# A change to a kernel

A Trainium2 kernel in raw Bass. Each change is traced through the code before it is run; then its result is given, and at the end why.

## The inputs

From the reference program:

~~~python
kernel_name = 'mk_decoder_postln_d1_seqx_r4_ef0be5'
~~~

The reference program's inputs, by name, type and shape:

~~~text
x: float32 [4, 512, 256]
ctx_768: float32 [4, 64, 192]
L0_attn_Wq: float32 [256, 256]
L0_attn_bq: float32 [256]
L0_attn_Wk: float32 [256, 256]
L0_attn_bk: float32 [256]
L0_attn_Wv: float32 [256, 256]
L0_attn_bv: float32 [256]
L0_attn_Wo: float32 [256, 256]
L0_attn_bo: float32 [256]
L0_xattn_w_q: float32 [256, 1024]
L0_xattn_w_k: float32 [192, 1024]
L0_xattn_w_v: float32 [192, 1024]
L0_xattn_w_out: float32 [1024, 256]
L0_xattn_b_out: float32 [256]
L0_ffn_Wg: float32 [8, 256]
L0_ffn_W1: float32 [8, 256, 1024]
L0_ffn_b1: float32 [8, 1024]
L0_ffn_W2: float32 [8, 1024, 256]
L0_ffn_b2: float32 [8, 256]
~~~

## The kernel

This version passes the check below. Parts that the changes do not touch are left out, as marked.

~~~python
import concourse.bass as bass
from concourse import mybir
from contextlib import ExitStack
F32 = mybir.dt.float32
F16 = mybir.dt.float16
I32 = mybir.dt.int32
U32 = mybir.dt.uint32
ALU = mybir.AluOpType
ACT = mybir.ActivationFunctionType
AX = mybir.AxisListType
NB, S, D = 4, 512, 256
T = NB * S
NQ = S // 128
NT = T // 128
DC = D // 128
H, HD = 16, 16
PAIRS = H // 2
GROUPS = H // 4
XH, XD, KV, DCOND = 16, 64, 64, 192
XA = XH * XD
NE, FF = 8, 1024
FM = FF // 128
SLOTS = 256
HALVES = SLOTS // 128
BLOCKS = (2 * T + NE * 127) // 128
TWO = (2 * T) // SLOTS
TILES = BLOCKS - TWO
ALONE = [3 * k + 2 for k in range(TILES - TWO - 1)] + [TILES - 1]
WORK = [TWO + ALONE.index(n) if n in ALONE else n - sum(k < n for k in ALONE) for n in range(TILES)]
assert sorted(WORK) == list(range(TILES))
def blocks_of(n):
    u = WORK[n]
    return (2 * u, 2 * u + 1) if u < TWO else (TWO + u,)
def width(n):
    return 128 * len(blocks_of(n))
def blocks_upto(n):
    return 16 * sum(len(blocks_of(m)) for m in range(n % 2, n + 1, 2))
EPS = 1e-5
WS = 64.0
XS = 16.0
QS = 4.0
NEG = -60000.0
STACK = 3 * HD
ROWS = 64
def max_items():
    items = []
    for t in range(NQ):
        pairs = max(1, 512 // (128 * (t + 1)))
        if PAIRS % pairs:
            pairs = 1
        items += [(t, p, pairs) for p in range(0, PAIRS, pairs)]
    return items
MAXES = max_items()
SIDES = ("even", "odd")
SCORES = [((0, 0, 0),), ((1, 0, 0),), ((0, 1, 0), (0, 3, 384)), ((1, 1, 0), (1, 3, 384)), ((0, 2, 0), (1, 2, 256))]
ITEMS = len(SCORES)
SUMS = [((0, 0, 0, 0), (0, 1, 1, 0)), ((1, 0, 2, 0), (1, 1, 3, 0), (3, 0, 2, 384), (3, 1, 3, 384)),
        ((2, 0, 4, 0), (2, 1, 4, 256))]
LAST_OF_SUM = (1, 3, 4)
RING = 4
STAGE = GROUPS * ITEMS
EARLY = (NB - 1) * NQ // 2
PIECES = [(kind, n) for n in range(2 * NB) for kind in ("A", "VW")]
M_KINDS = ("xT", "mT", "ct", "cx", "o", "xa", "O", "rt", "lg", "m", "S", "T")
R_KINDS = ("s", "st", "q", "v", "cT", "W", "kv", "A", "VW", "idle")
BANKS = {**dict.fromkeys(M_KINDS, ("M", 3)), **dict.fromkeys(R_KINDS, ("R", 2))}
FREED = {"xT": "xT.l", "ct": "ct.n", "cx": "cx.l", "o": "o.d", "xa": "xa.l", "O": "O.d", "rt": "rt.l", "lg": "lg.l",
         "W": "W.l", "kv": "kv.l", "VW": "VW.l", "T": "T.l", "cT": "cT.l"}
def freed(kind, *who):
    if kind == "S":
        return ("S.c" if who[1] // 2 == NQ - 1 else "S.d", *who)
    return (FREED.get(kind, kind), *who)
ORDER = """
# ... lines 74 to 115 left out
rt.l:5:0 vw:3:0 xa:3:0 xa.l:3:0 xa:3:1 xa.l:3:1 lg:5:0 ax:3:0 S:3:0 S.d:3:0 S:3:1 S.d:3:1 xe:3:0 lg.l:5:0 S:3:2 xs:3:0
S.d:3:2 S:3:3 xp:3:0 T:3:0 S.d:3:3 T.l:3:0 T:3:1 T.l:3:1 xe:3:1 S:3:4 xs:3:1 S.d:3:4 xp:3:1 S:3:5 S.d:3:5 O:3:0 xe:3:2
idle:207:3 S:3:6 O.d:3:0 T:3:2 S.c:3:6 xs:3:2 T.l:3:2 xp:3:2 T:3:3 S:3:7 T.l:3:3 S.c:3:7 S.m:3:3 S.p:3:3 O:3:1 O.d:3:1
r:3:2 T:3:4 T.l:3:4 T:3:5 T.l:3:5 idle:221:3 xe:3:3 xs:3:3 n:3:2 O:3:2 idle:228:3 O.d:3:2 xp:3:3 T:3:6 T.l:3:6 T:3:7
T.l:3:7 O:3:3 O.d:3:3 r:3:3 n:3:3
"""
def steps_of(text):
    parts = [word.split(":") for word in text.split()]
    return [(kind, int(b), int(n)) for kind, b, n in parts]
STEPS = steps_of(ORDER)
PLACE = {step: k for k, step in enumerate(STEPS)}
assert len(PLACE) == len(STEPS)
def twins(step):
    return [(side, *step[1:]) for side in SIDES] if step[0] == "m" else [step]
class Slots:
    def __init__(self, kinds, banks, full, empty):
        self.banks, self.full, self.empty = banks, full, empty
        self.uses = [use for step in STEPS if step[0] in kinds for use in twins(step)]
        self.place = {use: n for n, use in enumerate(self.uses)}
    def at(self, *step):
        use, k = self.place[step], len(self.banks)
        return use % k, use // k
class Tally:
    def __init__(self, *kinds):
        self.place = {step: n + 1 for n, step in enumerate(step for step in STEPS if step[0] in kinds)}
    def upto(self, *step):
        return self.place[step]
def flat(ap):
    return ap.rearrange("p a b -> p (a b)")
def positive(eng, sem, value):
    if not isinstance(value, int) or value > 0:
        eng.wait_ge(sem, value)
def three(nc, out, left, right, n):
    for k in range(n):
        for m, (a, b) in enumerate(((0, 0), (0, 1), (1, 0))):
            last = nc.tensor.matmul(out, left(a, k), right(b, k), start=(k == 0 and m == 0),
                                    stop=(k == n - 1 and m == 2))
    return last
def score_maxima(nc, k, banks, n, qs, ks):
    t, p0, pairs = MAXES[n]
    wide = 128 * (t + 1)
# ... lines 157 to 168 left out
def reduce_maxima(nc, rowmax, bank, n, par):
    t, p0, pairs = MAXES[n]
    wide = 128 * (t + 1)
    return nc.vector.tensor_reduce(rowmax[:, t, par * PAIRS + p0:par * PAIRS + p0 + pairs],
                                   bank[:, 0:pairs * wide].rearrange("p (n w) -> p n w", n=pairs), AX.X, ALU.max)
def attention_block(nc, ctx, dram, keep):
    def sb(name, shape, dt=F32):
        return ctx.enter_context(nc.sbuf_tensor(name, shape, dt))
    def sem(name):
        return ctx.enter_context(nc.semaphore(name))
    ident, ident16, causal = keep["ident"], keep["ident16"], keep["causal"]
    x2_all, wg, logits = keep["x2_all"], keep["wg"], keep["logits"]
    stamp, squares, pads = sb("stamp", [128, 2, 2, 128], F16), sb("squares", [128, 32]), sb("pads", [128, 1])
    power = sb("power", [128, 2 * NQ])
    x_tok = sb("x_tok", [128, NQ, D])
# ... lines 184 to 200 left out
    KT = NB * KV // 128
    with ExitStack() as early_only:
        def weight(name, shape, dt=F32):
            return early_only.enter_context(nc.sbuf_tensor(name, shape, dt))
# ... lines 205 to 230 left out
    R = [ctx.enter_context(nc.psum_tensor(f"R{i}", [128, 2, 512], F32)) for i in range(2)]
    MB = [ctx.enter_context(nc.psum_tensor(f"M{i}", [128, 512], F32)) for i in range(3)]
    PV = ctx.enter_context(nc.psum_tensor("PV", [128, 512], F32))
# ... lines 234 to 245 left out
    const_step, consts, stack_set, aug_set, pad_set, diag_set, bias_done = (
        sem("const_step"), sem("consts"), sem("stack_set"), sem("aug_set"), sem("pad_set"), sem("diag_set"),
        sem("bias_done"))
# ... lines 249 to 262 left out
    def kinds_of(x, hl):
        parts = ((0, 0, 1), (0, 1, 0))[x]
        at = [m for m in range(3) if parts[m] == hl]
        step = at[1] - at[0] if len(at) > 1 else 1
        return stamp[:, x, hl, :].rearrange("p (r e) -> p r e", r=2)[:, :, 0:STACK].rearrange(
            "p r (d m) -> p r d m", m=3)[:, :, :, at[0]:at[-1] + 1:step], len(at)
    def fold_done(eng):
        for n in range(2):
            eng.wait_ge(staged[n], len(PIECES) // 2 * 32)
    def freed_slot(eng, slots, *step):
        slot, value = slots.at(*step)
        eng.wait_ge(slots.empty[slot], value + 1)
    def filled(eng, slots, *step):
        slot, value = slots.at(*step)
        eng.wait_ge(slots.full[slot], value + 1)
        return slots.banks[slot], slots.empty[slot]
    def piece(row, par):
        return row.rearrange("p (b x r k) -> p r x b k", b=NB, r=2, x=2)[:, par, :, :, :]
    def diagonal(n, hl, par):
        rows, pairs = slice(64 * par, 64 * par + 64), slice(n % 2 * 4, n % 2 * 4 + 4)
        return rows, v_diag[rows, hl, pairs, :, par, :].rearrange("p k b n -> p (k b) n")
    def half_of(n, hl):
        return pT[:, n // 2 % 2, hl, n % 2 * 4:n % 2 * 4 + 4, :].rearrange("p k q -> p (k q)")
    def sums_before(use):
        return use // ITEMS * len(SUMS) + [k for k in range(len(SUMS)) if use % ITEMS <= LAST_OF_SUM[k]][0] + 1
    def keys(n, hl):
        return k_all[:, hl, n * 4:n * 4 + 4, :].rearrange("p k n -> p (k n)")
    block = ctx.enter_context(nc.Block())
    @block.sync
    def _(sp):
        def tokens(b, dst, done):
            sp.dma_start(dst[:, :, :], dram["x"][b * S:b * S + S, :]
                         .rearrange("(t p) d -> p t d", p=128)).then_inc(done, 16)
# ... lines 296 to 315 left out
        for kind, b, n in STEPS:
# ... lines 317 to 356 left out
            elif kind == "A.s":
# ... lines 358 to 363 left out
                for hl in range(2):
                    sp.dma_start(dst[:, hl, :, :], src[:, hl, :, :]).then_inc(staged[use % 2], 16)
            elif kind == "VW.s":
                use = use_of["VW", b]
# ... lines 368 to 372 left out
                for hl in range(2):
                    sp.dma_start(dst[:, hl, :, :], src[:, hl, :, :]).then_inc(staged[use % 2], 16)
            elif kind == "ax":
                if b == 0:
# ... lines 377 to 390 left out
    def _(pool):
        P = nc.gpsimd
        P.memset(ident[:, :], 0.0).then_inc(const_step, 1)
        P.memset(causal[:, :], 0.0).then_inc(const_step, 1)
        pool.wait_ge(const_step, 2)
        P.affine_select(out=ident[:, :], in_=ident[:, :], compare_op=ALU.not_equal, fill=1.0, base=0,
                        pattern=[[-1, 128]], channel_multiplier=1).then_inc(const_step, 1)
        P.affine_select(out=causal[:, :], in_=causal[:, :], compare_op=ALU.is_ge, fill=NEG, base=0,
                        pattern=[[-1, 128]], channel_multiplier=1).then_inc(const_step, 1)
        pool.wait_ge(const_step, 4)
        P.tensor_copy(ident16[:, :], ident[:, :]).then_inc(consts, 1)
        P.memset(stamp[:, :, :, :], 0.0).then_inc(stamp_clear, 1)
        P.memset(v_aug[:, 0, :, :, :], 1.0).then_inc(aug_set, 1)
# ... lines 404 to 406 left out
        for hl in range(2):
            P.memset(v_diag[:, hl, :, :, :, :].rearrange("p k b r n -> p (k b r n)"), 0.0).then_inc(diag_set, 1)
        P.memset(power[:, 0:NQ], EPS).then_inc(const_step, 1)
        P.memset(power[:, NQ:], -0.5).then_inc(const_step, 1)
        pool.wait_ge(const_step, 6)
        pool.wait_ge(aug_set, 2)
        pool.wait_ge(stack_set, 2)
        for kind, b, n in STEPS:
# ... lines 415 to 471 left out
    def _(act):
        A = nc.scalar
        def hi(out, slots, bank_of, scale, *step):
            bank, _ = filled(act, slots, *step)
            A.activation(out, bank_of(bank), ACT.Copy, scale=scale).then_inc(hi_done, 1)
        for kind, b, n in STEPS:
# ... lines 478 to 533 left out
            elif kind == "wg":
                act.wait_ge(wg_in, 16)
                A.activation(wg[:, 0, :, :], wg_f[:, :, :], ACT.Copy, scale=WS).then_inc(wg_hi, 1)
            elif kind in ("A", "VW"):
                use = use_of[kind, b]
# ... lines 539 to 587 left out
    def _(dve):
        V = nc.vector
        count = [0]
        def after(ins):
            count[0] += 1
            ins.then_inc(dve_step, 1)
            dve.wait_ge(dve_step, count[0])
        def lo(out, slots, bank_of, high, scale, *step):
            slot, _ = slots.at(*step)
            dve.wait_ge(hi_done, his.upto(*step))
            V.scalar_tensor_tensor(out, bank_of(slots.banks[slot]), scale, high, ALU.mult, ALU.subtract
                                   ).then_inc(slots.empty[slot], 1)
        def moments(n, buf):
            tiles = range(n % 2 * 2, n % 2 * 2 + 2)
            for t in tiles:
                last = V.bn_stats(stats[:, n // 2 * NQ + t, :], buf[:, t, :])
            after(last)
            dve.sem_inc(stats_seen, 1)
            for t in tiles:
                last = V.bn_aggr(meanvar[:, n // 2 * NQ + t, :], stats[:, n // 2 * NQ + t, :])
            last.then_inc(var_done, 1)
        dve.wait_ge(consts, 1)
        V.tensor_reduce(squares[:, :], ident[:, :].rearrange("p (j e) -> p e j", e=32), AX.X, ALU.add
                        ).then_inc(squares_sum, 1)
# ... lines 612 to 620 left out
        dve.wait_ge(b_in, 2 * 16)
        V.tensor_scalar(qk_bias[:, 0, :], qk_bias[:, 0, :], QS * HD ** -0.5, None, ALU.mult).then_inc(bias_done, 1)
        V.tensor_scalar(qk_bias[:, 1, :], qk_bias[:, 1, :], QS, None, ALU.mult).then_inc(bias_done, 1)
        for kind, b, n in STEPS:
            if kind == "xT.l":
                lo(xT[:, 1, n, :], g, lambda bank: bank[:, :], xT[:, 0, n, :], XS, "xT", b, n)
            elif kind == "wh" and n == 1:
                part = slice(2 * b, 2 * b + 2)
                dve.wait_ge(w_hi, b + 1)
                V.scalar_tensor_tensor(w_hl[:, 1, part, :, :].rearrange("p w c n -> p (w c n)"),
                                       w_f[:, part, :, :].rearrange("p w c n -> p (w c n)"), WS,
                                       w_hl[:, 0, part, :, :].rearrange("p w c n -> p (w c n)"),
                                       ALU.mult, ALU.subtract).then_inc(w_lo, 1)
            elif kind == "ql" and b == 0:
                freed_slot(dve, r, "q", b, n)
                V.tensor_tensor(qk[:, 1, 2 * n:2 * n + 2, :], (qf, first_k)[n][:, :, :], qk[:, 0, 2 * n:2 * n + 2, :],
                                ALU.subtract).then_inc(qlo_done, 1)
            elif kind == "W.l":
                rows = slice(b * 4, b * 4 + 4)
                lo(wqT[:, 1, rows, :].rearrange("p k n -> p (k n)"), r, lambda bank: flat(bank[:, :, :]),
                   wqT[:, 0, rows, :].rearrange("p k n -> p (k n)"), WS, "W", b, n)
            elif kind == "kv.l":
                if b < 2:
                    lo(keys(b, 1), r, lambda bank: flat(bank[:, :, :]), keys(b, 0), 1.0 / WS, "kv", b, n)
                else:
                    slot, _ = r.at("kv", b, n)
                    dve.wait_ge(hi_done, his.upto("kv", b, n))
                    for par in range(2):
                        rows, out = diagonal(b, 1, par)
# ... lines 650 to 658 left out
            elif kind == "wo.l":
                dve.wait_ge(wout_hi, 1)
                V.scalar_tensor_tensor(wout[:, 1, :, :].rearrange("p k n -> p (k n)"), flat(wout_f[:, :, :]), WS,
                                       wout[:, 0, :, :].rearrange("p k n -> p (k n)"),
                                       ALU.mult, ALU.subtract).then_inc(wout_lo, 1)
            elif kind == "wg.l":
                dve.wait_ge(wg_hi, 1)
                V.scalar_tensor_tensor(wg[:, 1, :, :], wg_f[:, :, :], WS, wg[:, 0, :, :], ALU.mult,
                                       ALU.subtract).then_inc(wg_lo, 1)
            elif kind == "VW.l":
                use = use_of["VW", b]
# ... lines 670 to 706 left out
            elif kind == "S.d":
# ... lines 708 to 711 left out
                V.tensor_tensor(e_x[:, t, n % 2 * 512:n % 2 * 512 + 512].rearrange("p (h k) -> p h k", k=KV), s3,
                                xmax[:, t, heads].unsqueeze(2).to_broadcast([128, XH // 2, KV]),
                                ALU.subtract).then_inc(empty, 1)
            elif kind == "S.m":
                for half in range(2):
                    freed_slot(dve, g, "S", b, 2 * n + half)
                V.tensor_reduce(xmax[:, n, :], e_x[:, n, :].rearrange("p (h k) -> p h k", h=XH), AX.X,
                                ALU.max).then_inc(xmax_done, 1)
            elif kind == "xs":
                dve.wait_ge(e_exp, b * NQ + n + 1)
# ... lines 722 to 736 left out
            elif kind == "rt.l":
# ... lines 738 to 740 left out
                after(V.tensor_scalar(high, both, XS, None, ALU.mult))
                V.scalar_tensor_tensor(low, both, XS, high, ALU.mult, ALU.subtract).then_inc(empty, 1)
            elif kind == "lg.l":
                bank, empty = filled(dve, g, "lg", b, n)
                V.tensor_scalar(logits[:, b * 2 * NE:(b + 1) * 2 * NE], bank[:, 0:2 * NE],
                                1.0 / (WS * XS), None, ALU.mult).then_inc(empty, 1)
    @block.tensor
    def _(pe):
        M = nc.tensor
        def opened(slots, *step):
            slot, value = slots.at(*step)
            positive(pe, slots.empty[slot], value)
            return slots.banks[slot], slots.full[slot]
        def transposed(src, kind, b, c):
            bank, full = opened(g, kind, b, c)
            for t in range(NQ):
                last = M.transpose(bank[:, t * 128:t * 128 + 128], src[:, t, c * 128:c * 128 + 128], ident[:, :])
            last.then_inc(full, 1)
        pe.wait_ge(consts, 1)
        for kind, b, n in STEPS:
            if kind == "xT":
# ... lines 762 to 971 left out
def expert_block(nc, ctx, dram, keep):
    ident, ident16, z = keep["ident"], keep["ident16"], keep["x2_all"]
    def sb(name, shape, dt=F32):
        return ctx.enter_context(nc.sbuf_tensor(name, shape, dt))
    def sem(name):
        return ctx.enter_context(nc.semaphore(name))
    before = sb("before", [128, 128], F16)
    ones16 = sb("ones16", [128, 128], F16)
    iota_e = sb("iota_e", [128, NE])
    iota_s = sb("iota_s", [128, 2, NE])
    iota_t = sb("iota_t", [128, 2, TILES + 1])
    iota_u = sb("iota_u", [128, 2, TILES + 1], I32)
    iota_h = sb("iota_h", [128, BLOCKS])
    wg, logits = keep["wg"], keep["logits"]
    top = sb("top", [128, NT, 8])
    topi = sb("topi", [128, NT, 8], U32)
    topf = sb("topf", [128, NT, 2])
    gap = sb("gap", [128, NT])
    table = sb("table", [128, 1])
    gate = sb("gate", [128, 2, NT])
    hot = sb("hot", [128, 2, NT, NE])
    hot16 = sb("hot16", [128, NT, NE], F16)
    run = sb("run", [128, 2, NT, NE])
    fits = sb("fits", [128, 2, NE, NE])
    tiles_e = sb("tiles_e", [128, 2, NE])
    upto = sb("upto", [128, 2, 2, NE])
    ahead = sb("ahead", [128, 2, NE])
    edge = sb("edge", [128, NE])
    jump = sb("jump", [128, NE])
    past = sb("past", [128, NT, NE])
# ... lines 1002 to 1007 left out
    row_f = sb("row_f", [128, 2, NT])
    iota_i = sb("iota_i", [128, 128], I32)
    iota_r = sb("iota_r", [128, 128], F16)
# ... lines 1011 to 1014 left out
    in_row = sb("in_row", [128, 2 * NT, 128], F16)
    in_half = sb("in_half", [128, 2, 2 * NT, BLOCKS], F16)
    src_f = sb("src_f", [128, BLOCKS])
    dst_f = sb("dst_f", [128, BLOCKS])
    spare_f = sb("spare_f", [128, BLOCKS])
    src = sb("src", [128, BLOCKS], I32)
# ... lines 1021 to 1047 left out
    HB = [ctx.enter_context(nc.psum_tensor(f"HB{i}", [128, 2, SLOTS], F32)) for i in range(4)]
    YB = [ctx.enter_context(nc.psum_tensor(f"YB{i}", [128, 2, D], F32)) for i in range(2)]
    XBS = [ctx.enter_context(nc.psum_tensor(f"XB{i}", [128, DC, SLOTS], F32)) for i in range(2)]
    LATE = NT // 2 - EARLY
    slot_map = YB[0][:, :, 0:BLOCKS]
    LB, rank, total = HB[2][:, 0, 0:LATE * 2 * NE], HB[3][:, 0, 0:128], HB[3][:, 0, 128:256]
    b1B = HB[3][:, 1, 0:FM * TILES].rearrange("p (m n) -> p m n", n=TILES)
    const_step, consts, rt_step, ranks = sem("ec_step"), sem("ec_done"), sem("rt_step"), sem("ranks")
    gap_done, gexp_done, slot_done, eid_done, b1_in = (
        sem("gap_done"), sem("gexp_done"), sem("slot_done"), sem("eid_done"), sem("b1_in"))
    x_stored, placed, mapped, src_done, dst_done = (
        sem("x_stored"), sem("placed"), sem("mapped"), sem("src_done"), sem("dst_done"))
# ... lines 1060 to 1079 left out
    def is_int(n, *values):
        return n in values
    def following(n, j, q):
        return n + 1, j + q, 1 - q
    def turned(k):
        return HB[k][:, :, :].rearrange("p m s -> p (m s)")[0:NE, :]
    def biases(k):
        return ((XBS[0], XBS[1]), (YB[0], YB[1]), (HB[0], HB[1]), (HB[2], HB[3]))[k]
    block = ctx.enter_context(nc.Block())
    @block.sync
    def _(sp):
        sp.dma_start(b1r[:, :], dram["b1"]).then_inc(b1_in, 16)
        sp.dma_start(b2[:, :], dram["b2"]).then_inc(b2_in, 16)
        for k in range(NT // NQ):
            sp.dma_start(dram["xs"][k * S:(k + 1) * S, :].rearrange("(t p) d -> p t d", p=128),
                         z[:, k * NQ:(k + 1) * NQ, :]).then_inc(x_stored, 16)
        sp.wait_ge(eid_done, 1)
        def owner(n):
            return nc.sync.value_load(eid[0:1, WORK[n]:WORK[n] + 1], min_val=0, max_val=NE - 1)
        def load_w1(n):
            e = owner(n)
            if n >= 2:
                sp.wait_ge(w1_split, n - 1)
            sp.dma_start(w1f[:, n % 2, :, :], dram["W1"][bass.ds(e * D, D), :]
                         .rearrange("(c p) f -> p c f", p=128)).then_inc(w1_in[n % 2], 16)
        def load_w2(n):
            e = owner(n)
            if n >= 2:
                sp.wait_ge(w2_split, n - 1)
            sp.dma_start(w2f[:, n % 2, :, :], dram["W2"][bass.ds(e * FF, FF), :]
                         .rearrange("(m p) d -> p m d", p=128)).then_inc(w2_in[n % 2], 16)
        for n in range(2):
            load_w1(n)
            load_w2(n)
        for n in range(2):
            sp.wait_ge(xg_in[n], blocks_upto(n))
        load_w1(2)
        for n in range(2, TILES):
            if n + 1 < TILES:
                load_w1(n + 1)
            load_w2(n)
        sp.wait_ge(y_out[0], blocks_upto(TILES - 1))
        sp.wait_ge(y_out[1], blocks_upto(TILES - 2))
        for k in range(NT // NQ):
            for c in range(2):
                sp.dma_start(parts[:, k * NQ:(k + 1) * NQ, c, :], dram["ys"][c * T + k * S:c * T + (k + 1) * S, :]
                             .rearrange("(t p) d -> p t d", p=128)).then_inc(parts_in[k], 16)
        for k in range(NT // NQ):
            sp.wait_ge(z_done, k + 1)
            sp.dma_start(dram["out"][k * S:(k + 1) * S, :].rearrange("(t p) d -> p t d", p=128),
                         z[:, k * NQ:(k + 1) * NQ, :]).then_inc(stored, 16)
        sp.wait_ge(stored, NT // NQ * 16)
    @block.gpsimd
    def _(pool):
        P = nc.gpsimd
        P.memset(before[:, :], 0.0).then_inc(const_step, 1)
        P.memset(ones16[:, :], 1.0).then_inc(const_step, 1)
        P.iota(topi[:, 0, :], pattern=[[1, NE]], base=0, channel_multiplier=0).then_inc(const_step, 1)
        for k, (one, two) in enumerate((((1, 0), ([[1, (TILES + 1 - TWO) // 2], [0, 2]], TWO)),
                                        ((-2, BLOCKS - 2), ([[-1, TILES + 1 - TWO]], TILES - 1 - TWO)))):
            P.iota(iota_u[:, k, 0:TWO], pattern=[[one[0], TWO]], base=one[1],
                   channel_multiplier=0).then_inc(const_step, 1)
            P.iota(iota_u[:, k, TWO:], pattern=two[0], base=two[1] if k else TWO,
                   channel_multiplier=0).then_inc(const_step, 1)
        P.memset(power[:, 0:NQ], EPS).then_inc(const_step, 1)
        P.memset(power[:, NQ:2 * NQ], -0.5).then_inc(const_step, 1)
        P.memset(power[:, 2 * NQ:], -1.0).then_inc(const_step, 1)
        P.iota(iota_i[:, :], pattern=[[1, 128]], base=0, channel_multiplier=0).then_inc(const_step, 1)
        P.iota(token_i[:, :], pattern=[[128, NT]], base=0, channel_multiplier=1).then_inc(const_step, 1)
        P.iota(own_i[:, :], pattern=[[128, BLOCKS]], base=0, channel_multiplier=1).then_inc(const_step, 1)
        pool.wait_ge(const_step, 13)
        P.affine_select(out=before[:, :], in_=before[:, :], compare_op=ALU.is_ge, fill=1.0, base=0,
                        pattern=[[-1, 128]], channel_multiplier=1).then_inc(consts, 1)
        P.tensor_copy(iota_e[:, :], topi[:, 0, :]).then_inc(consts, 1)
        P.tensor_copy(iota_t[:, :, :], iota_u[:, :, :]).then_inc(consts, 1)
        P.tensor_copy(iota_r[:, :], iota_i[:, :]).then_inc(consts, 1)
        P.tensor_copy(token_f[:, 1, :], token_i[:, :]).then_inc(consts, 1)
        P.tensor_copy(own_f[:, :], own_i[:, :]).then_inc(consts, 1)
        P.tensor_copy(iota_h[:, :], iota_i[:, 0:BLOCKS]).then_inc(consts, 1)
        pool.wait_ge(consts, 7)
        P.tensor_scalar(token_f[:, 0, :], token_f[:, 1, :], 0.5, None, ALU.mult).then_inc(consts, 1)
        pool.wait_ge(consts, 8)
        pool.wait_ge(halves_found, 1)
        for c in range(2):
# ... lines 1164 to 1168 left out
        def gather(n):
            if n >= 2:
                pool.wait_ge(xt_full, n - 1)
            for t, at in enumerate(blocks_of(n)):
                pool.indirect_dma_start(out=xg[:, n % 2, t, :], out_offset=None, in_=dram["xs"],
                                        in_offset=bass.IndirectOffsetOnAxis(src[:, at:at + 1], 0)
                                        ).then_inc(xg_in[n % 2], 16)
        def scatter(n):
            pool.wait_ge(y_done, n + 1)
            for t, at in enumerate(blocks_of(n)):
                pool.indirect_dma_start(out=dram["ys"], in_=y[:, n % 2, t, :], in_offset=None,
                                        out_offset=bass.IndirectOffsetOnAxis(dst[:, at:at + 1], 0)
                                        ).then_inc(y_out[n % 2], 16)
        pool.wait_ge(src_done, 1)
        for n in range(4):
            gather(n)
# ... lines 1185 to 1196 left out
        def add_part(k):
            rows = slice(k * NQ, (k + 1) * NQ)
            pool.wait_ge(bias_added, 2 * k + 2)
            pool.wait_ge(part_done, k)
            P.tensor_tensor(z[:, rows, :], z[:, rows, :], parts[:, rows, 1, :], ALU.add).then_inc(part_added, 1)
        def root(k):
            pool.wait_ge(var_done, k + 1)
            P.tensor_tensor(rstd[:, k % 2, :], meanvar[:, k % 2, :, 1], power[:, 0:NQ], ALU.add).then_inc(pool_step, 1)
            pool.wait_ge(pool_step, 3 * k + 1)
            P.tensor_tensor(rstd[:, k % 2, :], rstd[:, k % 2, :], power[:, NQ:2 * NQ], ALU.pow).then_inc(pool_step, 1)
            pool.wait_ge(pool_step, 3 * k + 2)
            P.tensor_tensor(shift[:, k % 2, :], rstd[:, k % 2, :], meanvar[:, k % 2, :, 0], ALU.mult).then_inc(pool_step, 1)
            pool.wait_ge(pool_step, 3 * k + 3)
            P.tensor_tensor(shift[:, k % 2, :], shift[:, k % 2, :], power[:, 2 * NQ:], ALU.mult).then_inc(rstd_done, 1)
# ... lines 1211 to 1215 left out
    def _(act):
        A = nc.scalar
# ... lines 1218 to 1223 left out
        A.activation(gate[:, 1, :], gap[:, :], ACT.Exp).then_inc(gexp_done, 1)
        act.wait_ge(consts, 7)
        A.activation(table[:, :], iota_e[:, 0:1], ACT.Gelu)
        def x_high(n, q):
            act.wait_ge(xt_full, n + 1)
            A.activation(xT[:, q, 0:DC, 0:width(n)], XBS[q][:, :, 0:width(n)], ACT.Copy, scale=XS).then_inc(xt_hi, 1)
        def w1_high(n, j, q):
            act.wait_ge(w1_in[q], j * 16 + 16)
            if not is_int(n, 0, 1):
                act.wait_ge(h_full, 4 * n - 4)
            A.activation(w1[:, q, 0, :, :].rearrange("p c f -> p (c f)"),
                         w1f[:, q, :, :].rearrange("p c f -> p (c f)"), ACT.Copy, scale=WS).then_inc(w1_hi, 1)
        def output(n):
            q, size = n % 2, len(blocks_of(n))
            if n >= 2:
                act.wait_ge(y_out[q], blocks_upto(n - 2))
            act.wait_ge(y_full, n + 1)
            A.activation(y[:, q, 0:size, :], YB[q][:, 0:size, :], ACT.Copy, scale=1.0 / (WS * XS)).then_inc(y_done, 1)
        def w2_high(n, j, q):
            act.wait_ge(w2_in[q], j * 16 + 16)
            if not is_int(n, 0, 1):
                act.wait_ge(y_full, n - 1)
            A.activation(w2[:, q, 0, :, :].rearrange("p m d -> p (m d)"),
                         w2f[:, q, :, :].rearrange("p m d -> p (m d)"), ACT.Copy, scale=WS).then_inc(w2_hi, 1)
# ... lines 1248 to 1276 left out
        def weigh(k):
            act.wait_ge(parts_in[k], 2 * 16)
            for t in range(k * NQ, (k + 1) * NQ):
                last = A.activation(parts[:, t, 1, :], parts[:, t, 1, :], ACT.Copy, scale=gate[:, 1, t:t + 1])
            last.then_inc(part_done, 1)
        def normalize(k):
            act.wait_ge(rstd_done, k + 1)
            for t in range(k * NQ, (k + 1) * NQ):
                last = A.activation(z[:, t, :], z[:, t, :], ACT.Identity, bias=shift[:, k % 2, t % NQ:t % NQ + 1],
                                    scale=rstd[:, k % 2, t % NQ:t % NQ + 1])
            last.then_inc(z_done, 1)
# ... lines 1288 to 1295 left out
    def _(dve):
        V = nc.vector
        count = [0]
        def after(ins):
            count[0] += 1
            ins.then_inc(rt_step, 1)
            dve.wait_ge(rt_step, count[0])
        def wide(ap, *shape):
            return ap.to_broadcast([128, *shape])
        for n in range(LATE):
            dve.wait_ge(lt_hi, n + 1)
            V.scalar_tensor_tensor(xT[:, n % 2, DC:, :], XBS[n % 2][:, :, :], XS, xT[:, n % 2, 0:DC, :],
                                   ALU.mult, ALU.subtract).then_inc(lt_lo, 1)
        dve.wait_ge(lg_done, LATE)
        after(V.tensor_scalar(logits[:, EARLY * 2 * NE:], LB, 1.0 / (WS * XS), None, ALU.mult))
        dve.wait_ge(consts, 7)
        for t in range(NT):
            last = V.max(top[:, t, :], logits[:, t * NE:t * NE + NE])
        after(last)
        V.tensor_tensor(gap[:, :], top[:, :, 1], top[:, :, 0], ALU.subtract).then_inc(gap_done, 1)
        for t in range(NT):
            last = V.max_index(topi[:, t, :], top[:, t, :], logits[:, t * NE:t * NE + NE])
        after(last)
        after(V.tensor_copy(topf[:, :, :], topi[:, :, 0:2]))
# ... lines 1320 to 1322 left out
        after(last)
        V.tensor_tensor(hot16[:, :, :], hot[:, 0, :, :], hot[:, 1, :, :], ALU.add).then_inc(hot_done, 1)
        V.tensor_scalar(iota_s[:, 0, :], iota_e[:, :], float(SLOTS), 128.0, ALU.mult, ALU.add)
        V.tensor_scalar(iota_s[:, 1, :], iota_e[:, :], float(SLOTS), None, ALU.mult)
        dve.wait_ge(ranks, 1)
        after(V.tensor_copy(run[:, 0, :, :], total.rearrange("p (t e) -> p t e", e=NE)))
        cur = 0
        for k in (1, 2, 4, 8):
            V.tensor_copy(run[:, 1 - cur, 0:k, :], run[:, cur, 0:k, :])
            after(V.tensor_tensor(run[:, 1 - cur, k:, :], run[:, cur, k:, :], run[:, cur, 0:NT - k, :], ALU.add))
            cur = 1 - cur
        after(V.tensor_tensor(fits[:, :, :, :], wide(run[:, cur, NT - 1, :].unsqueeze(1).unsqueeze(3), 2, NE, NE),
                              wide(iota_s[:, :, :].unsqueeze(2), 2, NE, NE), ALU.is_gt))
        after(V.tensor_reduce(tiles_e[:, :, :], fits[:, :, :, :], AX.X, ALU.add))
        after(V.tensor_tensor(tiles_e[:, 1, :], tiles_e[:, 1, :], tiles_e[:, 0, :], ALU.subtract))
        after(V.tensor_copy(upto[:, 0, :, :], tiles_e[:, :, :]))
        at = 0
# ... lines 1340 to 1349 left out
        after(V.tensor_tensor(eid_c[:, :], eid_p[:, 0, :], eid_p[:, 1, :], ALU.add))
        V.tensor_scalar(eid[:, :], eid_c[:, :], NE - 1.0, None, ALU.min).then_inc(eid_done, 1)
        V.tensor_scalar(own_e[:, :], eid_c[0:NE, :], token_f[0:NE, 1, 0:1], None, ALU.is_equal).then_inc(own_done, 1)
        V.tensor_tensor(ahead[:, :, :], upto[:, at, :, :], tiles_e[:, :, :], ALU.subtract)
        V.tensor_scalar(edge[:, :], tiles_e[:, 0, :], float(SLOTS), None, ALU.mult)
        after(V.tensor_tensor(run[:, 1 - cur, :, :], run[:, cur, :, :],
                              total.rearrange("p (t e) -> p t e", e=NE), ALU.subtract))
        V.scalar_tensor_tensor(jump[:, :], upto[:, at, 0, :], 2.0, ahead[:, 1, :], ALU.mult, ALU.add)
        after(V.tensor_tensor(run[:, cur, :, :], run[:, 1 - cur, :, :],
                              rank.rearrange("p (t e) -> p t e", e=NE), ALU.add))
        V.tensor_scalar(jump[:, :], jump[:, :], -128.0, 128.0 * (BLOCKS - 1), ALU.mult, ALU.add)
        after(V.tensor_tensor(past[:, :, :], run[:, cur, :, :], wide(edge[:, :].unsqueeze(1), NT, NE), ALU.is_ge))
        after(V.tensor_tensor(past[:, :, :], past[:, :, :], wide(jump[:, :].unsqueeze(1), NT, NE), ALU.mult))
        after(V.scalar_tensor_tensor(pos[:, :, :], wide(ahead[:, 0, :].unsqueeze(1), NT, NE), float(SLOTS),
                                     run[:, cur, :, :], ALU.mult, ALU.add))
        after(V.tensor_tensor(pos[:, :, :], pos[:, :, :], past[:, :, :], ALU.add))
        after(V.tensor_tensor(pick[:, :, :, :], hot[:, :, :, :], wide(pos[:, :, :].unsqueeze(1), 2, NT, NE), ALU.mult))
        after(V.tensor_reduce(slot_f[:, :, :], pick[:, :, :, :], AX.X, ALU.add))
# ... lines 1368 to 1372 left out
        after(V.tensor_tensor(in_half[:, 1, :, :], wide(half_f[:, :].unsqueeze(2), 2 * NT, BLOCKS),
                              wide(iota_h[:, :].unsqueeze(1), 2 * NT, BLOCKS), ALU.is_equal))
        V.tensor_scalar(in_half[:, 1, 0:NT, :], in_half[:, 1, 0:NT, :], 2.0, None, ALU.mult).then_inc(halves_found, 1)
        for c in range(2):
            for t in range(NT):
                V.tensor_scalar(in_row[:, c * NT + t, :], iota_r[:, :], row_f[:, c, t:t + 1], None,
                                ALU.is_equal).then_inc(placed, 1)
        dve.wait_ge(mapped, 1)
        after(V.tensor_copy(src_f[:, :], slot_map[:, 0, :]))
        V.tensor_copy(src[:, :], src_f[:, :]).then_inc(src_done, 1)
        dve.wait_ge(gexp_done, 1)
        after(V.tensor_scalar(gap[:, :], gate[:, 1, :], 1.0, None, ALU.add))
        after(V.reciprocal(gate[:, 0, :], gap[:, :]))
# ... lines 1386 to 1392 left out
        def ready(n, q):
            dve.wait_ge(xt_hi, n + 1)
            at = slice(0, width(n))
            V.scalar_tensor_tensor(xT[:, q, DC:, at], XBS[q][:, :, at], XS, xT[:, q, 0:DC, at],
                                   ALU.mult, ALU.subtract).then_inc(xt_done, 1)
        def w1_low(n, q):
            dve.wait_ge(w1_hi, n + 1)
            V.scalar_tensor_tensor(w1[:, q, 1, :, :].rearrange("p c f -> p (c f)"),
                                   w1f[:, q, :, :].rearrange("p c f -> p (c f)"), WS,
                                   w1[:, q, 0, :, :].rearrange("p c f -> p (c f)"),
                                   ALU.mult, ALU.subtract).then_inc(w1_split, 1)
        def w2_low(n, q):
            dve.wait_ge(w2_hi, n + 1)
            V.scalar_tensor_tensor(w2[:, q, 1, :, :].rearrange("p m d -> p (m d)"),
                                   w2f[:, q, :, :].rearrange("p m d -> p (m d)"), WS,
                                   w2[:, q, 0, :, :].rearrange("p m d -> p (m d)"),
                                   ALU.mult, ALU.subtract).then_inc(w2_split, 1)
        def step(n, j, q):
            if not is_int(n, 0, TILES - 1):
# ... lines 1412 to 1414 left out
            for b in range(4):
                pair, at = slice(2 * b, 2 * b + 2), slice(0, width(n))
                dve.wait_ge(h_gelu, 4 * n + b + 1)
                V.tensor_scalar(h[:, q, 0, pair, at], hf[:, pair, at], XS, None, ALU.mult).then_inc(h_hi, 1)
                dve.wait_ge(h_hi, 4 * n + b + 1)
                V.scalar_tensor_tensor(h[:, q, 1, pair, at], hf[:, pair, at], XS, h[:, q, 0, pair, at],
                                       ALU.mult, ALU.subtract).then_inc(h_split, 1)
                if (n, b) == (0, 1):
                    ready(1, 1)
# ... lines 1424 to 1435 left out
        def add_bias(k):
            dve.wait_ge(bias_full, k + 1)
            for t, bank in enumerate(biases(k)):
                rows = slice(k * NQ + 2 * t, k * NQ + 2 * t + 2)
                V.tensor_tensor(z[:, rows, :], bank[:, :, :], z[:, rows, :], ALU.add).then_inc(bias_added, 1)
# ... lines 1441 to 1468 left out
    def _(pe):
        M = nc.tensor
        def keep_running(n, blocks):
            for k in range(n):
                M.matmul(HB[k % 2][:, :, :].rearrange("p m (n w) -> p (m n) w", w=128)[:, 0:blocks, :], ident16[:, :],
                         ident16[:, :].unsqueeze(1).to_broadcast([128, blocks, 128]), start=True, stop=True)
        def router(n):
            pe.wait_ge(lt_lo, n + 1)
            for t in range(2):
                at = (2 * n + t) * NE
                last = three(nc, LB[:, at:at + NE], lambda hl, c: xT[:, n % 2, hl * DC + c, t * 128:t * 128 + 128],
                             lambda hl, c: wg[:, hl, c, :], DC)
            last.then_inc(lg_done, 1)
# ... lines 1482 to 1489 left out
        router(LATE - 1)
        pe.wait_ge(consts, 7)
        pe.wait_ge(hot_done, 1)
        hot2 = hot16[:, :, :].rearrange("p t e -> p (t e)")
        M.matmul(rank, before[:, :], hot2, start=True, stop=True)
        M.matmul(total, ones16[:, :], hot2, start=True, stop=True).then_inc(ranks, 1)
        for i in range(2 * NT):
            pe.wait_ge(placed, i + 1)
            if i % NT == 0:
                pe.wait_ge(halves_set, i // NT + 1)
            last = M.matmul(slot_map, in_row[:, i, :], in_half[:, :, i, :], start=i == 0, stop=i == 2 * NT - 1)
# ... lines 1501 to 1508 left out
        def transposes(n, j, q):
            pe.wait_ge(xg_in[q], blocks_upto(n))
            if n >= 2:
                pe.wait_ge(xt_done, n - 1)
            for c in range(DC):
                for t in range(len(blocks_of(n))):
                    last = M.transpose(XBS[q][:, c, t * 128:t * 128 + 128], xg[:, q, t, c * 128:c * 128 + 128],
                                       ident[:, :])
            last.then_inc(xt_full, 1)
        def second(n, j, q):
            pe.wait_ge(h_split, 4 * n + 4)
            pe.wait_ge(w2_split, n + 1)
            if not is_int(n, 0, 1):
                pe.wait_ge(y_done, n - 1)
            size = len(blocks_of(n))
            for t in range(size):
                for m in range(FM):
                    for a, b in ((0, 0), (0, 1), (1, 0)):
                        last = M.matmul(YB[q][:, t, :], h[:, q, a, m, t * 128:t * 128 + 128], w2[:, q, b, m, :],
                                        start=((m, a, b) == (0, 0, 0)), stop=((m, a) == (FM - 1, 1)))
            last.then_inc(y_full, 1)
# ... lines 1530 to 1566 left out
def decoder_layer(nc, dram):
    def buffers(ctx, keep, *names):
        for name, shape, dt in names:
            keep[name] = ctx.enter_context(nc.sbuf_tensor(name, shape, dt))
    with ExitStack() as outer:
        keep = {"dram": dram}
        buffers(outer, keep, ("ident", [128, 128], F32), ("ident16", [128, 128], F16), ("x2_all", [128, NT, D], F32),
                ("wg", [128, 2, DC, NE], F16), ("logits", [128, NT * NE], F32))
        with ExitStack() as ctx:
            buffers(ctx, keep, ("causal", [128, 128], F16))
            attention_block(nc, ctx, dram, keep)
        with ExitStack() as ctx:
            expert_block(nc, ctx, dram, keep)
_INS = {"x": "x", "ctx_768": "cond", "L0_attn_Wq": "Wq", "L0_attn_bq": "bq", "L0_attn_Wk": "Wk", "L0_attn_bk": "bk",
# ... lines 1581 to 1584 left out
def kernel(**inputs):
# ... lines 1586 to 1590 left out
    for name, short in _INS.items():
# ... lines 1592 to 1594 left out
        elif short in ("bq", "bk"):
# ... lines 1596 to 1600 left out
        dram[short] = nc.dram_tensor("in_" + short, a.shape, mybir.dt.from_np(a.dtype), kind="ExternalInput").ap()
    dram["out"] = nc.dram_tensor("out", (T, D), F32, kind="ExternalOutput").ap()
    for name, shape, dt in (("qk", (NB * 4 * D, S), F16), ("ax", (NB * 128, 2 * DC * XA), F16),
                            ("vw", (NB * 128, 2 * PAIRS * D), F16),
                            ("xs", (T, D), F32), ("ys", (2 * T + BLOCKS * 128, D), F32)):
        dram[name] = nc.dram_tensor("scratch_" + name, shape, dt).ap()
# ... lines 1607 to 1610 left out
~~~

## The check

Each version is built for the chip and then run in the instruction-level simulator with its race detector on. The run must end, and the outputs must be finite and agree with the reference within bounds. A version can fail by a data race, a semaphore race, a deadlock, NaN or inf, wrong values, a read of memory that it has not written, or a refusal by the build. The simulator fills memory that was never written with NaN and refuses most reads of bytes that still belong to an earlier tile. The race detector takes semaphore waits and drains, with what follows from them, as order. Queue order serves between TensorE's matmuls and transposes, except in the row-tile case below; on another engine it does not order a compute instruction's write after an earlier compute instruction's read, whatever the distance. It also counts as data races, when nothing orders them, two engines on one PSUM bank and 32-partition quadrant, reads included; two matmuls from different row tiles of one tiling mode into one bank and quadrant; and two Pool instructions in which different Q7 cores both read or both write the same 16 partitions, the cores being counted from each operand's start partition. A wait on an engine's compute instruction covers its earlier compute instructions. Most reads of SBUF or PSUM bytes last written under another tensor's name are refused, padding included.

## Change 1, to the kernel above

~~~diff
--- before.py
+++ after.py
@@ -35,6 +35,7 @@
     return 128 * len(blocks_of(n))
 def blocks_upto(n):
     return 16 * sum(len(blocks_of(m)) for m in range(n % 2, n + 1, 2))
+ROWS_AT_ONCE = 8
 EPS = 1e-5
 WS = 64.0
 XS = 16.0
@@ -116,8 +117,8 @@
 rt.l:5:0 vw:3:0 xa:3:0 xa.l:3:0 xa:3:1 xa.l:3:1 lg:5:0 ax:3:0 S:3:0 S.d:3:0 S:3:1 S.d:3:1 xe:3:0 lg.l:5:0 S:3:2 xs:3:0
 S.d:3:2 S:3:3 xp:3:0 T:3:0 S.d:3:3 T.l:3:0 T:3:1 T.l:3:1 xe:3:1 S:3:4 xs:3:1 S.d:3:4 xp:3:1 S:3:5 S.d:3:5 O:3:0 xe:3:2
 idle:207:3 S:3:6 O.d:3:0 T:3:2 S.c:3:6 xs:3:2 T.l:3:2 xp:3:2 T:3:3 S:3:7 T.l:3:3 S.c:3:7 S.m:3:3 S.p:3:3 O:3:1 O.d:3:1
-r:3:2 T:3:4 T.l:3:4 T:3:5 T.l:3:5 idle:221:3 xe:3:3 xs:3:3 n:3:2 O:3:2 idle:228:3 O.d:3:2 xp:3:3 T:3:6 T.l:3:6 T:3:7
-T.l:3:7 O:3:3 O.d:3:3 r:3:3 n:3:3
+r:3:2 T:3:4 T.l:3:4 T:3:5 T.l:3:5 idle:221:3 xe:3:3 xs:3:3 n:3:2 O:3:2 tp:0:0 tp:1:0 idle:228:3 O.d:3:2 xp:3:3 T:3:6 T.l:3:6 T:3:7
+T.l:3:7 O:3:3 tp:2:0 tp:3:0 tp:4:0 tp:5:0 O.d:3:3 r:3:3 n:3:3
 """
 def steps_of(text):
     parts = [word.split(":") for word in text.split()]
@@ -177,7 +178,7 @@
     def sem(name):
         return ctx.enter_context(nc.semaphore(name))
     ident, ident16, causal = keep["ident"], keep["ident16"], keep["causal"]
-    x2_all, wg, logits = keep["x2_all"], keep["wg"], keep["logits"]
+    x2_all, wg, logits, top, topi = keep["x2_all"], keep["wg"], keep["logits"], keep["top"], keep["topi"]
     stamp, squares, pads = sb("stamp", [128, 2, 2, 128], F16), sb("squares", [128, 32]), sb("pads", [128, 1])
     power = sb("power", [128, 2 * NQ])
     x_tok = sb("x_tok", [128, NQ, D])
@@ -744,6 +745,13 @@
                 bank, empty = filled(dve, g, "lg", b, n)
                 V.tensor_scalar(logits[:, b * 2 * NE:(b + 1) * 2 * NE], bank[:, 0:2 * NE],
                                 1.0 / (WS * XS), None, ALU.mult).then_inc(empty, 1)
+            elif kind == "tp":
+                freed_slot(dve, g, "lg", b, 0)
+                for t in (2 * b, 2 * b + 1):
+                    last = V.max(top[:, t, :], logits[:, t * NE:t * NE + NE])
+                after(last)
+                for t in (2 * b, 2 * b + 1):
+                    V.max_index(topi[:, t, :], top[:, t, :], logits[:, t * NE:t * NE + NE])
     @block.tensor
     def _(pe):
         M = nc.tensor
@@ -982,16 +990,14 @@
     iota_t = sb("iota_t", [128, 2, TILES + 1])
     iota_u = sb("iota_u", [128, 2, TILES + 1], I32)
     iota_h = sb("iota_h", [128, BLOCKS])
-    wg, logits = keep["wg"], keep["logits"]
-    top = sb("top", [128, NT, 8])
-    topi = sb("topi", [128, NT, 8], U32)
+    wg, logits, top, topi = keep["wg"], keep["logits"], keep["top"], keep["topi"]
+    iota_8 = sb("iota_8", [128, NE], U32)
     topf = sb("topf", [128, NT, 2])
     gap = sb("gap", [128, NT])
     table = sb("table", [128, 1])
     gate = sb("gate", [128, 2, NT])
     hot = sb("hot", [128, 2, NT, NE])
     hot16 = sb("hot16", [128, NT, NE], F16)
-    run = sb("run", [128, 2, NT, NE])
     fits = sb("fits", [128, 2, NE, NE])
     tiles_e = sb("tiles_e", [128, 2, NE])
     upto = sb("upto", [128, 2, 2, NE])
@@ -1050,7 +1056,7 @@
     XBS = [ctx.enter_context(nc.psum_tensor(f"XB{i}", [128, DC, SLOTS], F32)) for i in range(2)]
     LATE = NT // 2 - EARLY
     slot_map = YB[0][:, :, 0:BLOCKS]
-    LB, rank, total = HB[2][:, 0, 0:LATE * 2 * NE], HB[3][:, 0, 0:128], HB[3][:, 0, 128:256]
+    LB, rank, total = HB[2][:, 0, 0:LATE * 2 * NE], HB[3][:, 0, 0:NT * NE], HB[2][:, 1, 0:NE]
     b1B = HB[3][:, 1, 0:FM * TILES].rearrange("p (m n) -> p m n", n=TILES)
     const_step, consts, rt_step, ranks = sem("ec_step"), sem("ec_done"), sem("rt_step"), sem("ranks")
     gap_done, gexp_done, slot_done, eid_done, b1_in = (
@@ -1134,7 +1140,7 @@
         P = nc.gpsimd
         P.memset(before[:, :], 0.0).then_inc(const_step, 1)
         P.memset(ones16[:, :], 1.0).then_inc(const_step, 1)
-        P.iota(topi[:, 0, :], pattern=[[1, NE]], base=0, channel_multiplier=0).then_inc(const_step, 1)
+        P.iota(iota_8[:, :], pattern=[[1, NE]], base=0, channel_multiplier=0).then_inc(const_step, 1)
         for k, (one, two) in enumerate((((1, 0), ([[1, (TILES + 1 - TWO) // 2], [0, 2]], TWO)),
                                         ((-2, BLOCKS - 2), ([[-1, TILES + 1 - TWO]], TILES - 1 - TWO)))):
             P.iota(iota_u[:, k, 0:TWO], pattern=[[one[0], TWO]], base=one[1],
@@ -1150,7 +1156,7 @@
         pool.wait_ge(const_step, 13)
         P.affine_select(out=before[:, :], in_=before[:, :], compare_op=ALU.is_ge, fill=1.0, base=0,
                         pattern=[[-1, 128]], channel_multiplier=1).then_inc(consts, 1)
-        P.tensor_copy(iota_e[:, :], topi[:, 0, :]).then_inc(consts, 1)
+        P.tensor_copy(iota_e[:, :], iota_8[:, :]).then_inc(consts, 1)
         P.tensor_copy(iota_t[:, :, :], iota_u[:, :, :]).then_inc(consts, 1)
         P.tensor_copy(iota_r[:, :], iota_i[:, :]).then_inc(consts, 1)
         P.tensor_copy(token_f[:, 1, :], token_i[:, :]).then_inc(consts, 1)
@@ -1309,11 +1315,11 @@
         dve.wait_ge(lg_done, LATE)
         after(V.tensor_scalar(logits[:, EARLY * 2 * NE:], LB, 1.0 / (WS * XS), None, ALU.mult))
         dve.wait_ge(consts, 7)
-        for t in range(NT):
+        for t in range(EARLY * 2, NT):
             last = V.max(top[:, t, :], logits[:, t * NE:t * NE + NE])
         after(last)
         V.tensor_tensor(gap[:, :], top[:, :, 1], top[:, :, 0], ALU.subtract).then_inc(gap_done, 1)
-        for t in range(NT):
+        for t in range(EARLY * 2, NT):
             last = V.max_index(topi[:, t, :], top[:, t, :], logits[:, t * NE:t * NE + NE])
         after(last)
         after(V.tensor_copy(topf[:, :, :], topi[:, :, 0:2]))
@@ -1323,15 +1329,9 @@
         after(last)
         V.tensor_tensor(hot16[:, :, :], hot[:, 0, :, :], hot[:, 1, :, :], ALU.add).then_inc(hot_done, 1)
         V.tensor_scalar(iota_s[:, 0, :], iota_e[:, :], float(SLOTS), 128.0, ALU.mult, ALU.add)
-        V.tensor_scalar(iota_s[:, 1, :], iota_e[:, :], float(SLOTS), None, ALU.mult)
+        after(V.tensor_scalar(iota_s[:, 1, :], iota_e[:, :], float(SLOTS), None, ALU.mult))
         dve.wait_ge(ranks, 1)
-        after(V.tensor_copy(run[:, 0, :, :], total.rearrange("p (t e) -> p t e", e=NE)))
-        cur = 0
-        for k in (1, 2, 4, 8):
-            V.tensor_copy(run[:, 1 - cur, 0:k, :], run[:, cur, 0:k, :])
-            after(V.tensor_tensor(run[:, 1 - cur, k:, :], run[:, cur, k:, :], run[:, cur, 0:NT - k, :], ALU.add))
-            cur = 1 - cur
-        after(V.tensor_tensor(fits[:, :, :, :], wide(run[:, cur, NT - 1, :].unsqueeze(1).unsqueeze(3), 2, NE, NE),
+        after(V.tensor_tensor(fits[:, :, :, :], wide(total.unsqueeze(1).unsqueeze(3), 2, NE, NE),
                               wide(iota_s[:, :, :].unsqueeze(2), 2, NE, NE), ALU.is_gt))
         after(V.tensor_reduce(tiles_e[:, :, :], fits[:, :, :, :], AX.X, ALU.add))
         after(V.tensor_tensor(tiles_e[:, 1, :], tiles_e[:, 1, :], tiles_e[:, 0, :], ALU.subtract))
@@ -1351,17 +1351,15 @@
         V.tensor_scalar(eid[:, :], eid_c[:, :], NE - 1.0, None, ALU.min).then_inc(eid_done, 1)
         V.tensor_scalar(own_e[:, :], eid_c[0:NE, :], token_f[0:NE, 1, 0:1], None, ALU.is_equal).then_inc(own_done, 1)
         V.tensor_tensor(ahead[:, :, :], upto[:, at, :, :], tiles_e[:, :, :], ALU.subtract)
-        V.tensor_scalar(edge[:, :], tiles_e[:, 0, :], float(SLOTS), None, ALU.mult)
-        after(V.tensor_tensor(run[:, 1 - cur, :, :], run[:, cur, :, :],
-                              total.rearrange("p (t e) -> p t e", e=NE), ALU.subtract))
-        V.scalar_tensor_tensor(jump[:, :], upto[:, at, 0, :], 2.0, ahead[:, 1, :], ALU.mult, ALU.add)
-        after(V.tensor_tensor(run[:, cur, :, :], run[:, 1 - cur, :, :],
-                              rank.rearrange("p (t e) -> p t e", e=NE), ALU.add))
+        after(V.tensor_scalar(edge[:, :], tiles_e[:, 0, :], float(SLOTS), None, ALU.mult))
+        after(V.scalar_tensor_tensor(jump[:, :], upto[:, at, 0, :], 2.0, ahead[:, 1, :], ALU.mult, ALU.add))
         V.tensor_scalar(jump[:, :], jump[:, :], -128.0, 128.0 * (BLOCKS - 1), ALU.mult, ALU.add)
-        after(V.tensor_tensor(past[:, :, :], run[:, cur, :, :], wide(edge[:, :].unsqueeze(1), NT, NE), ALU.is_ge))
+        run = rank.rearrange("p (t e) -> p t e", e=NE)
+        dve.wait_ge(ranks, 2)
+        after(V.tensor_tensor(past[:, :, :], run, wide(edge[:, :].unsqueeze(1), NT, NE), ALU.is_ge))
         after(V.tensor_tensor(past[:, :, :], past[:, :, :], wide(jump[:, :].unsqueeze(1), NT, NE), ALU.mult))
         after(V.scalar_tensor_tensor(pos[:, :, :], wide(ahead[:, 0, :].unsqueeze(1), NT, NE), float(SLOTS),
-                                     run[:, cur, :, :], ALU.mult, ALU.add))
+                                     run, ALU.mult, ALU.add))
         after(V.tensor_tensor(pos[:, :, :], pos[:, :, :], past[:, :, :], ALU.add))
         after(V.tensor_tensor(pick[:, :, :, :], hot[:, :, :, :], wide(pos[:, :, :].unsqueeze(1), 2, NT, NE), ALU.mult))
         after(V.tensor_reduce(slot_f[:, :, :], pick[:, :, :, :], AX.X, ALU.add))
@@ -1373,13 +1371,14 @@
         after(V.tensor_tensor(in_half[:, 1, :, :], wide(half_f[:, :].unsqueeze(2), 2 * NT, BLOCKS),
                               wide(iota_h[:, :].unsqueeze(1), 2 * NT, BLOCKS), ALU.is_equal))
         V.tensor_scalar(in_half[:, 1, 0:NT, :], in_half[:, 1, 0:NT, :], 2.0, None, ALU.mult).then_inc(halves_found, 1)
-        for c in range(2):
-            for t in range(NT):
-                V.tensor_scalar(in_row[:, c * NT + t, :], iota_r[:, :], row_f[:, c, t:t + 1], None,
-                                ALU.is_equal).then_inc(placed, 1)
+        rows_f = row_f[:, :, :].rearrange("p c t -> p (c t)")
+        for k in range(2 * NT // ROWS_AT_ONCE):
+            at_k = slice(k * ROWS_AT_ONCE, (k + 1) * ROWS_AT_ONCE)
+            V.tensor_tensor(in_row[:, at_k, :], wide(iota_r[:, :].unsqueeze(1), ROWS_AT_ONCE, 128),
+                            wide(rows_f[:, at_k].unsqueeze(2), ROWS_AT_ONCE, 128), ALU.is_equal).then_inc(placed, 1)
         dve.wait_ge(mapped, 1)
+        V.tensor_copy(src[:, :], slot_map[:, 0, :]).then_inc(src_done, 1)
         after(V.tensor_copy(src_f[:, :], slot_map[:, 0, :]))
-        V.tensor_copy(src[:, :], src_f[:, :]).then_inc(src_done, 1)
         dve.wait_ge(gexp_done, 1)
         after(V.tensor_scalar(gap[:, :], gate[:, 1, :], 1.0, None, ALU.add))
         after(V.reciprocal(gate[:, 0, :], gap[:, :]))
@@ -1491,10 +1490,15 @@
         pe.wait_ge(consts, 7)
         pe.wait_ge(hot_done, 1)
         hot2 = hot16[:, :, :].rearrange("p t e -> p (t e)")
-        M.matmul(rank, before[:, :], hot2, start=True, stop=True)
-        M.matmul(total, ones16[:, :], hot2, start=True, stop=True).then_inc(ranks, 1)
+        for t in range(NT):
+            last = M.matmul(total, ones16[:, :], hot16[:, t, :], start=t == 0, stop=t == NT - 1)
+        last.then_inc(ranks, 1)
+        M.matmul(rank, before[:, :], hot2, start=True, stop=False)
+        for t in range(1, NT):
+            last = M.matmul(rank[:, t * NE:], ones16[:, :], hot2[:, 0:(NT - t) * NE], start=False, stop=t == NT - 1)
+        last.then_inc(ranks, 1)
         for i in range(2 * NT):
-            pe.wait_ge(placed, i + 1)
+            pe.wait_ge(placed, i // ROWS_AT_ONCE + 1)
             if i % NT == 0:
                 pe.wait_ge(halves_set, i // NT + 1)
             last = M.matmul(slot_map, in_row[:, i, :], in_half[:, :, i, :], start=i == 0, stop=i == 2 * NT - 1)
@@ -1571,7 +1575,8 @@
     with ExitStack() as outer:
         keep = {"dram": dram}
         buffers(outer, keep, ("ident", [128, 128], F32), ("ident16", [128, 128], F16), ("x2_all", [128, NT, D], F32),
-                ("wg", [128, 2, DC, NE], F16), ("logits", [128, NT * NE], F32))
+                ("wg", [128, 2, DC, NE], F16), ("logits", [128, NT * NE], F32), ("top", [128, NT, 8], F32),
+                ("topi", [128, NT, 8], U32))
         with ExitStack() as ctx:
             buffers(ctx, keep, ("causal", [128, 128], F16))
             attention_block(nc, ctx, dram, keep)
~~~

### Trace

1. Hunks, in order.
   - `ROWS_AT_ONCE = 8`.
   - `ORDER` gains `tp:0:0` to `tp:5:0` near its end.
   - `attention_block` takes `top` and `topi` from `keep`. A DVE branch `tp` runs `V.max` and `V.max_index` on tiles 2b and 2b+1.
   - Expert SBUF: `top`, `topi` and `run` leave, and `iota_8` comes.
   - `total` moves from HB3 to `HB[2][:, 1, 0:NE]`. `rank` stays in HB3.
   - Pool's iota goes to `iota_8`.
   - The expert top-k loops cover tiles 12 to 15 only.
   - The DVE prefix scan over `run` is removed. `fits` reads `total`. `past` and `pos` read `rank`, after `ranks` 2.
   - `in_row` is built by four wide compares, with four `placed` increments.
   - `src` is copied straight from PSUM.
   - PE: 16 matmuls accumulate `total`, 16 accumulate `rank`, and the `placed` waits become `i // 8 + 1`.
   - `top` and `topi` are allocated in the outer scope.

2. Constants: NT = 16, NE = 8, EARLY = 3·4//2 = 6, LATE = 8 − 6 = 2, BLOCKS = 5112//128 = 39, TWO = 16, TILES = 23. The early steps b = 0..5 cover tiles 0 to 11. The expert block's `range(EARLY * 2, NT)` is 12..15. Together they cover each tile once.

3. The `tp` steps in the tables. `twins` expands only "m", `Slots` and `Tally` select by kind, and "tp" is in neither `M_KINDS` nor `R_KINDS`, so no ring position moves. The six triples are distinct, so `len(PLACE) == len(STEPS)` holds. The printed engine loops are `if/elif` chains that ignore kinds they do not name, as DVE-only kinds such as "xs" need. Parts of those loops are left out, and no conclusion is drawn from them.

4. Does `tp` read finished logits? `lg.l` writes `logits[:, b*16:(b+1)*16]` and increments `empty`. `tp` begins `freed_slot(dve, g, "lg", b, 0)`, which waits `slots.empty[slot]` to `value + 1`, the count that this `lg.l` brings. Tile t = 2b reads columns 16b..16b+7, and t = 2b+1 the next eight. For b = 5 that is columns 80..95, written by `lg.l:5:0`, which precedes every `tp` in the order. The Trainium skill warns that program order alone does not make a VectorE read after write safe; here a semaphore stands between. Later increments on the same sem belong to later uses of the bank, each opened by PE only after the previous release, so the count cannot be met early. `S.m` waits in the same late manner.

5. `top` to `max_index`: `after(last)` increments `dve_step` and waits its own count, which also covers the first tile's max. `max_index` has no increment. Its reader is `after(V.tensor_copy(topf[:, :, :], topi[:, :, 0:2]))` in the expert block. Before it come several `after` waits on DVE, the first being `after(V.tensor_scalar(logits[:, EARLY * 2 * NE:], ...))`. A wait on an instruction covers the engine's earlier ones, so `topi` 0..11 is written. Each `top` and `topi` entry is written once, so no write follows a read.

6. Names and ownership. `top` and `topi` keep one name through both blocks, being allocated in `outer`, so the expert reads meet bytes written under the same name. `iota_8` is written by Pool's iota, and `const_step` 13 is waited before `tensor_copy(iota_e, iota_8)`. The count is 2 memsets + 1 iota + 4 + 3 memsets + 3 iotas = 13, unchanged. No printed line still uses the removed `run` buffer or `cur`. The omitted lines by the `upto` scan and after `slot_f` cannot be checked for it.

7. Space. The attention block grows by 512 + 512 = 1024 bytes per partition. The expert block loses `run` (1024 bytes) and gains 32. The attention total cannot be formed from the printed part.

8. `total` in the bank of LB. LB is `HB[2][:, 0, 0:32]`; `total` lies at columns 256..263 of that bank, and `start=t == 0` clears the whole bank's bits. PE first waits `hot_done`, incremented by DVE after `after(V.tensor_scalar(logits[...], LB, ...))`. The LB reading has therefore ended, and LB is not accumulated again. `keep_running` writes HB0 and HB1 only. The 16 matmuls each have N = 8, with `hot16[:, t, :]` moving, and end as the column sums for each expert on all 128 partitions. This equals the old last row of the scan.

9. `rank` by hand. The first matmul writes 128 columns with `start=True`. Trip t = 1 adds `hot2[:, 0:120]` to columns 8..127; t = 8 adds `hot2[:, 0:64]` to 64..127; t = 15 adds `hot2[:, 0:8]` to 120..127. Block u receives blocks u−1 down to 0, the exclusive sum over earlier tiles, plus the within-tile count from `before`. The old value was inclusive − total + rank, which is the same. Can `stop=False` on most columns matter? The Trainium skill's PSUM page states that the last flag has no observable effect and that a matmul without the first flag adds where the bit is set. The first matmul set every bit of those columns.

10. PSUM bank overlap between engines. After `ranks` 1 DVE reads HB2 (`fits`) while PE writes HB3 for `rank`: different banks. After `ranks` 2, `past` and `pos` read HB3. Could PE write `b1B`, also in HB3, meanwhile, with `own_done` given earlier? The printed PE order goes from the rank chain straight to the `i` loop, whose first act is `pe.wait_ge(placed, 1)`. The first `placed` increment sits on a DVE compare behind both `past` and `pos`, each followed by an `after` wait. So any later PE write to HB2 or HB3 comes after DVE's readings.

11. Both `ranks` increments come from PE in program order, on the last matmul of each chain, and the Trainium skill states that matmuls complete in order. Wait 1 cannot be met by the rank chain, nor wait 2 without it.

12. DVE hazards around the removed scan. `iota_s[:, 0]` and `[:, 1]` now end in an `after`, ahead of `fits`. `ahead` is covered by `after(edge)`, then `jump` reads `ahead[:, 1]` and is itself followed by a wait. The in-place `jump` has no wait of its own, but `after(past)` stands between it and the multiply that reads it. `edge` is complete before `past`. Every link is covered.

13. Operand rules. `fits`: `total` in PSUM broadcast to [128,2,8,8] against SBUF. `past`: `run` in PSUM, `edge` in SBUF. `pos`: `ahead` in SBUF, `run` in PSUM. Each has one PSUM tensor input, which the Trainium skill's PSUM page permits for VectorE. All outputs are in SBUF.

14. `in_row`: k = 0 fills rows 0..7, k = 1 fills 8..15, k = 3 fills 24..31. `rows_f` flattens [c, t] to c·16 + t, the old index. Shapes are [128,8,128] on both sides, with fp16 and fp32 inputs converted to fp32 inside the engine; integers below 128 are exact. PE waits: i = 0 → 1, i = 7 → 1, i = 8 → 2, i = 16 → 3, i = 31 → 4. Four increments exist, so nothing printed starves. An omitted wait on `placed` above 4 would, but none is printed.

15. `src` now copies fp32 `slot_map[:, 0, :]` to int32 directly. The old path went through an exact fp32 copy, so the conversion has the same input. `src_done` is on that write. `src_f` comes next under `after`. The bank is still held by PE's `mapped` signal, and `second(0)` writes YB0 only after `h_split` 4, DVE work issued after these reads.

16. Weighing. No fault follows from the printed lines. The riskiest new access is DVE reading `rank` in HB3 after `own_done`, with `b1B` in the same bank; `pe.wait_ge(placed, i // ROWS_AT_ONCE + 1)` at i = 0 closes it. What remains is 1024 bytes in the attention block, the omitted parts of the engine loops, and omitted users of `placed` or `run`. The forecast is a pass.

Verdict before the run: it passes the check (chance of passing: 83 in 100).

### Result

The version passed the check. It also gave the right result on a Trainium2 chip.

## Why change 1 passed

A near version failed with a data race:

~~~text
RaceCondition: Single-core race (core 0)
READ(iota_s) without proper synchronization with prior op WRITE(iota_s) which is DVE instruction #562, but this READ is only synchronized with DVE instructions through #561.
Prior Instruction I-7632 : DVE TensorScalarPtr out=[dt.float32@iota_s_set:[[16, 128], [1, 8]]] in=[dt.float32@iota_e_set:[[8, 128], [1, 8]], 256, 128] op0=AluOpType.mult reverse0=False op1=AluOpType.add reverse1=False apply_transpose=False is_tensor_scalar_addr=False is_scalar_tensor_tensor=False is_tensor_tensor_scan=False negate_second_output=False 
[cut]
~~~

From that version to this one:

~~~diff
--- before.py
+++ after.py
@@ -1330,5 +1330,5 @@
         V.tensor_tensor(hot16[:, :, :], hot[:, 0, :, :], hot[:, 1, :, :], ALU.add).then_inc(hot_done, 1)
         V.tensor_scalar(iota_s[:, 0, :], iota_e[:, :], float(SLOTS), 128.0, ALU.mult, ALU.add)
-        V.tensor_scalar(iota_s[:, 1, :], iota_e[:, :], float(SLOTS), None, ALU.mult)
+        after(V.tensor_scalar(iota_s[:, 1, :], iota_e[:, :], float(SLOTS), None, ALU.mult))
         dve.wait_ge(ranks, 1)
         after(V.tensor_tensor(fits[:, :, :, :], wide(total.unsqueeze(1).unsqueeze(3), 2, NE, NE),
~~~

The fragile place is the removed prefix scan. In the kernel above, `iota_s` was written by two DVE instructions with no `after`. The later `after(V.tensor_copy(run[:, 0, :, :], ...))` and the scan's own `after` calls covered them before `fits` read `iota_s`.

The change deletes those waits, so `fits` follows `dve.wait_ge(ranks, 1)`. That wait reaches back through PE only to `hot_done`, whose increment sits on `hot16`, just before the `iota_s` writes. The line that keeps it right is `after(V.tensor_scalar(iota_s[:, 1, :], ...))`; its wait also covers the `iota_s[:, 0, :]` write in front of it.

The near version lacks that `after`. Its message names I-7632, DVE #562, a multiply-add by 256 and 128: the `iota_s[:, 0, :]` write. It says the read is ordered only through #561, which is likely `hot16`. The message is cut before the reader; it is likely `fits`.

The deciding rule, that a wait on an instruction covers the engine's earlier ones while queue order does not make DVE's read safe, comes from the check. The VectorE page says that AWS's compiler treats a same-engine read after write as needing a semaphore. What the near version would do on a chip is not run.

The trace in hindsight. The forecast was right. Step 12 decided it: it lists the removed scan's dependents and closes `iota_s` by the new `after` ahead of `fits`, the line whose absence raced in the near version. It did not say why `ranks` 1 fails to cover those writes. Step 16 named the `rank` reading in HB3 as the riskiest access instead; step 10 closes that one soundly.

Steps 3, 6, 7 and 14 left omitted lines open: other uses of `run`, the attention space total, engine branches and any further `placed` wait. The pass settles these for build and simulator, and the chip run gave the right result.

To carry over. When a change removes a chain of waited instructions on VectorE, list earlier unwaited writes that the chain's waits also covered. Check that a wait through another engine reaches past those writes, not only to the one before them.
